# A change to a kernel

A Trainium2 kernel in raw Bass. Each change is traced through the code before it is run; then its result is given, and at the end why.

## The inputs

From the reference program:

~~~python
kernel_name = 'mk_conv_preact_d2_conv_nchw256_r4_c5e8cd'
~~~

The reference program's inputs, by name, type and shape:

~~~text
x: float32 [32, 64, 28, 28]
L0_conv_w1: float32 [256, 64, 3, 3]
L0_conv_bn1_scale: float32 [256]
L0_conv_bn1_bias: float32 [256]
L0_conv_bn1_mean: float32 [256]
L0_conv_bn1_var: float32 [256]
L0_conv_w2: float32 [256, 64, 3, 3]
L0_conv_bn2_scale: float32 [256]
L0_conv_bn2_bias: float32 [256]
L0_conv_bn2_mean: float32 [256]
L0_conv_bn2_var: float32 [256]
L0_conv_lambdas: float32 [4]
L1_conv_masks: float32 [8, 128, 128]
L1_conv_conv_w: float32 [1, 3, 7, 7]
L1_conv_in_gamma: float32 [64]
L1_conv_in_beta: float32 [64]
~~~

## The kernel

This version passes the check below. Parts that the changes do not touch are left out, as marked.

~~~python
from contextlib import ExitStack
import numpy as np
import concourse.bass as bass
from concourse import mybir
ALU = mybir.AluOpType
ACT = mybir.ActivationFunctionType
AX_X = mybir.AxisListType.X
F32 = mybir.dt.float32
BF16 = mybir.dt.bfloat16
F16 = mybir.dt.float16
P = 128
B, C, H, W = 32, 64, 28, 28
HW = H * W
HALF = HW // 2
RH = H // 2
NT = B // 2
G = 4
PW = W + 2
PAD = (H + 2) * PW
PADX = PAD + 32
KS = 5
CH = 4
CP = CH * W
NJ = H // CH
MB, MH, MW = 8, 128, 128
KW = 7
NCH = 3
EPS = 1e-5
ROUND = 1.5 * 2.0 ** 23
SHIFT = 2.0 ** 11
# ... lines 31 to 51 stand in the diff
    def __init__(self, h, off):
        self.known = isinstance(h, int)
        self.h, self.off = h, off
        self.t = h * 2 + off if off else h * 2
        self.half = h + off // 2 if off // 2 else h
        self.par = off % 2
    def runs(self):
        return not self.known or 0 <= self.t < NT
def wait(eng, sem, count):
    if isinstance(count, int) and count <= 0:
        return
    eng.wait_ge(sem, count)
UNITS = ["c2_0", "c1_0", "c2_1", "join", "c1_1", "y"]
SKEW = {"join": 0, "c1": 1, "c2": 2, "y": 3}
# ... lines 66 to 78 left out
def build(nc, x, w1, w2, par, scale1, masks, att_w, cst, sel, out):
# ... lines 80 to 86 left out
    with ctx:
        def sb(name, shape, dt):
            return ctx.enter_context(nc.sbuf_tensor(name, shape, dt))
        def sem(name):
            return ctx.enter_context(nc.semaphore(name))
# ... lines 92 to 101 left out
        S2 = sb("S2", [P, 2, 2, 2, PAD], BF16)
# ... lines 103 to 107 left out
        red = sb("red", [CP, NCH, NJ + 2, 4], F32)
# ... lines 109 to 130 left out
        cs = sb("cs", [P, K_N], F32)
        atw = sb("atw", [CH * KW, NCH * 3 * CH], F32)
        band = sb("band", [CP, NCH * 3 * CH, W], F32)
        prm = sb("prm", [P, Q_N], F32)
        pv = sb("pv", [P, 4], F32)
# ... lines 136 to 150 left out
        mh = sb("mh", [MW, MB, H], F32)
# ... lines 152 to 157 left out
        w1f = late(4, KS * 2 * P)
# ... lines 159 to 162 left out
        w1s = ctx.enter_context(nc.sbuf_tensor("w1s", [P, KS, 2 * P], F16))
        scale_s = ctx.enter_context(nc.sbuf_tensor("scale_s", [P, 2 * P], F16))
        w2s = ctx.enter_context(nc.sbuf_tensor("w2s", [P, 2, 9, 64], BF16))
        big = [ctx.enter_context(nc.psum_tensor(f"big{i}", [P, 2, 512], F32)) for i in range(3)]
        small = [ctx.enter_context(nc.psum_tensor(f"small{i}", [P, 512], F32)) for i in range(2)]
# ... lines 168 to 173 stand in the diff
        mix_ready, beta_ready, beta_sum = sem("mix_ready"), sem("beta_ready"), sem("beta_sum")
        mask_h, mask_hs, mask_hw, mask_mix, mask_turned, mask_rows = (
            sem(n) for n in ("mask_h", "mask_hs", "mask_hw", "mask_mix", "mask_turned", "mask_rows"))
        mask_stored, band_made, band_ready, half_ready = (
            sem(n) for n in ("mask_stored", "band_made", "band_ready", "half_ready"))
        stats1, stats2, stats3 = sem("stats1"), sem("stats2"), sem("stats3")
        local1, local2 = sem("local1"), sem("local2")
        group1, group2 = sem("group1"), sem("group2")
        mean1, mean2 = sem("mean1"), sem("mean2")
        steps1, steps2, steps3 = sem("steps1"), sem("steps2"), sem("steps3")
        var1, var2 = sem("var1"), sem("var2")
        rstd1, rstd2 = sem("rstd1"), sem("rstd2")
        rstd2_kept = sem("rstd2_kept")
        bias1 = sem("bias1")
        signed, joined, packed = sem("signed"), sem("joined"), sem("packed")
        spread = [sem(f"spread{i}") for i in range(2)]
        conv1_done, rounded1, whole1 = sem("conv1_done"), sem("rounded1"), sem("whole1")
        parted1, gated = sem("parted1"), sem("gated")
        conv2_done, rounded2, whole2, split = sem("conv2_done"), sem("rounded2"), sem("whole2"), sem("split")
        acc0_ready, y_done, y_added = sem("acc0_ready"), sem("y_done"), sem("y_added")
        block_relu, x1_ready = sem("block_relu"), sem("x1_ready")
        mask_bc = [sem(f"mask_bc{i}") for i in range(2)]
        u_ready, u_kept, diag_ready, turned, maxed, pooled = (
            sem(n) for n in ("u_ready", "u_kept", "diag_ready", "turned", "maxed", "pooled"))
        mask_col = sem("mask_col")
        att_done, sigm, att_stored = sem("att_done"), sem("sigm"), sem("att_stored")
        att_bc = [sem(f"att_bc{i}") for i in range(2)]
        o_ready, fin_relu, fin_added = sem("o_ready"), sem("fin_relu"), sem("fin_added")
        stored = [sem(f"stored{i}") for i in range(2)]
        def waits_apart(eng, a, *waits):
            if a.known:
                for s, count in waits:
                    wait(eng, s, count)
                return
            counts = [eng.to_reg(count) for _, count in waits]
            eng.wait_ge(cst_in, 16)
            for (s, _), count in zip(waits, counts):
                eng.wait_ge(s, count)
        block = ctx.enter_context(nc.Block())
        @block.sync
        def _(sp):
            def load_x(a):
                if not a.runs():
                    return
                waits_apart(sp, a, (x_in[a.par], a.half * 16))
                sp.dma_start(X[:, a.t, :], x_v[a.t]).then_inc(x_in[a.par], 16)
            def spread_signs(a):
                if not a.runs():
                    return
                waits_apart(sp, a, (packed, a.t * 2 + 2), (conv1_done, a.t * 2 - 2))
# ... lines 224 to 228 left out
                sp.dma_start(R[0:64, a.par, :, :], same).then_inc(spread[a.par], 16)
                sp.dma_start(R[64:P, a.par, :, :], moved).then_inc(spread[a.par], 16)
            def load_mask(a):
                if not a.runs():
                    return
                waits_apart(sp, a, (u_ready, a.t - 1))
                for i in range(2):
                    sp.dma_start(mask_b[64 * i:64 * i + 64, a.par, :],
                                 m_dram[a.t * 2 + i].partition_broadcast(64)).then_inc(mask_bc[a.par], 16)
            def store_attention(a):
                if a.par == 0 or not a.runs():
                    return
                waits_apart(sp, a, (sigm, a.half + 1))
                sp.dma_start(a_group[a.half], att_s[:, :]).then_inc(att_stored, 16)
            def load_attention(a):
                if not a.runs():
                    return
                waits_apart(sp, a, (att_stored, (a.half + 1) * 16), (o_ready, a.t - 1))
                for i in range(2):
                    sp.dma_start(att_b[64 * i:64 * i + 64, a.par, :],
                                 a_dram[a.t * 2 + i].partition_broadcast(64)).then_inc(att_bc[a.par], 16)
            def store_out(a):
                if not a.runs():
                    return
                waits_apart(sp, a, (fin_added, a.t + 1))
                sp.dma_start(out_v[a.t], o[:, a.t, :]).then_inc(stored[a.par], 16)
            def step(h, j):
                load_x(Pair(h, j + 2))
                load_mask(Pair(h, j - 3))
                store_attention(Pair(h, j - 5))
                if Pair(h, j - 5).par == 1:
                    load_attention(Pair(h, j - 6))
# ... lines 261 to 298 stand in the diff
                    pool.tensor_tensor(r1[:, bass.ds(a.t, 1)], ve1[:, a.par:a.par + 1], mhalf[:, 0:1],
                                       ALU.pow).then_inc(rstd1, 1)
            def power2(a):
# ... lines 302 to 308 left out
                waits_apart(pool, a, (rstd2, a.t + 1), (turned, a.t * 3 - 3))
                pool.tensor_scalar(diag[:, a.par, :], cs[:, K_ID:K_ID + P + 2], r2p[:, a.par:a.par + 1], 1.0,
                                   ALU.mult, ALU.mult).then_inc(diag_ready, 1)
                pool.tensor_copy(r2[:, bass.ds(a.t, 1)], r2p[:, a.par:a.par + 1]).then_inc(rstd2_kept, 1)
            def mask_column(a):
# ... lines 314 to 317 left out
                pool.tensor_copy(red[:, 2, 1:NJ + 1, 2 * a.par:2 * a.par + 2].rearrange("p j b -> p b j"),
                                 mT[:, bass.ds(a.t * 2, 2), :])\
                    .then_inc(mask_col, 1)
            def attend(a):
                if a.runs():
                    pool.wait_ge(u_kept, a.t + 1)
                    pool.wait_ge(att_bc[a.par], (a.half + 1) * 32)
                    pool.tensor_tensor(o[:, a.t, :], o[:, a.t, :], att_b[:, a.par, :], ALU.mult).then_inc(o_ready, 1)
            def add_x(a):
                if a.runs():
                    pool.wait_ge(block_relu, a.t + 1)
                    pool.tensor_tensor(X[:, a.t, :], X[:, a.t, :], acc0[:, a.par, :], ALU.add).then_inc(x1_ready, 1)
            def scale3(a):
                if not a.runs():
                    return
                waits_apart(pool, a, (stats3, a.t * 3 + 3), (fin_relu, a.t - 1))
                pool.tensor_copy(tmp3[:, 6:7], r2[:, bass.ds(a.t, 1)]).then_inc(steps3, 1)
                rstd = tmp3[:, 6:7]
                chain = [(tmp3[:, 0:1], mv3[:, a.par, 1:2], rstd, ALU.mult),
                         (tmp3[:, 1:2], tmp3[:, 0:1], rstd, ALU.mult),
                         (tmp3[:, 2:3], tmp3[:, 1:2], cs[:, K_EPS:K_EPS + 1], ALU.add),
# ... lines 339 to 343 left out
                for n, (dst, one, two, op) in enumerate(chain):
                    pool.wait_ge(steps3, a.t * CHAIN3 + n + 1)
                    pool.tensor_tensor(dst, one, two, op).then_inc(steps3, 1)
            def last_sum(a):
                if a.runs():
                    pool.wait_ge(fin_relu, a.t + 1)
                    pool.tensor_tensor(o[:, a.t, :], o[:, a.t, :], X[:, a.t, :], ALU.add)\
                        .then_inc(fin_added, 1)
            def step(h, j):
                add_x(Pair(h, j - 4))
                scale3(Pair(h, j - 7))
                power1(Pair(h, j))
                power2(Pair(h, j - 4))
# ... lines 357 to 373 stand in the diff
            act.wait_ge(w1_in, 16)
            act.activation(w1s[:, :, :].rearrange("p k o -> p (k o)"), w1f, ACT.Sign).then_inc(w1_signs, 1)
            act.wait_ge(scale_in, 16)
            act.activation(scale_s[:, :], scale_f, ACT.Sign).then_inc(w1_signs, 1)
            def sign_x(a):
                if not a.runs():
                    return
                act.wait_ge(mean1, a.t + 1)
                wait(act, joined, a.t)
                act.activation(signs[:, :], X[:, a.t, :], ACT.Sign, bias=nm1[:, a.par:a.par + 1]).then_inc(signed, 1)
            def pack_signs(a):
                if not a.runs():
                    return
                wait(act, cleared, 1)
                act.wait_ge(joined, a.t + 1)
                b = Pair(a.h, a.off - 1)
                if b.runs():
                    act.wait_ge(spread[b.par], (b.half + 1) * 32)
                for i in range(2):
                    first_at = PW + 1 + i * RH * PW
                    act.activation(E[:, first_at:first_at + RH * PW].rearrange("p (h w) -> p h w", w=PW)[:, :, 0:W],
                                   big[unit_slot("join")][:, i, 0:HALF].rearrange("p (h w) -> p h w", w=W),
                                   ACT.Copy).then_inc(packed, 1)
            def round_sums1(a, q):
                if not a.runs():
                    return
                act.wait_ge(conv1_done, a.t * 2 + q + 1)
                wait(act, whole1, a.t * 2 + q)
                act.activation(round1[:, :].rearrange("p (a n) -> p a n", a=2),
                               big[unit_slot(f"c1_{q}")][:, :, 0:HALF], ACT.Identity,
                               bias=cs[:, K_ROUND:K_ROUND + 1], scale=1.0 / IMG).then_inc(rounded1, 1)
                act.wait_ge(rounded1, a.t * 2 + q + 1)
                wait(act, gated, a.t * 4 + 2 * q - 2)
                act.activation(first[:, q, :], round1[:, :], ACT.Identity, bias=cs[:, K_ROUND + 1:K_ROUND + 2])\
                   .then_inc(whole1, 1)
            def round_sums2(a, i):
# ... lines 410 to 413 left out
                act.activation(round2[:, :].rearrange("p (a n) -> p a n", a=2),
                               big[unit_slot(f"c2_{i}")][:, :, 0:HALF], ACT.Identity,
                               bias=cs[:, K_ROUND:K_ROUND + 1]).then_inc(rounded2, 1)
                act.wait_ge(rounded2, a.t * 2 + i + 1)
                wait(act, y_done, a.t - 1)
                act.activation(RD[:, a.par, i, 0, :], round2[:, :], ACT.Identity,
                               bias=cs[:, K_ROUND + 1:K_ROUND + 2]).then_inc(whole2, 1)
            def start_sum(a):
# ... lines 422 to 425 left out
                act.activation(acc0[:, a.par, :], X[:, a.t, :], ACT.Identity, bias=b1[:, a.par:a.par + 1],
                               scale=r1[:, bass.ds(a.t, 1)]).then_inc(acc0_ready, 1)
            def relu_block(a):
                if a.runs():
                    act.wait_ge(y_added, a.t + 1)
                    act.activation(acc0[:, a.par, :], acc0[:, a.par, :], ACT.Relu).then_inc(block_relu, 1)
            def keep_u(a):
# ... lines 433 to 435 left out
            def sigmoid(a):
# ... lines 437 to 441 left out
            def last_relu(a):
                if not a.runs():
                    return
                act.wait_ge(steps3, (a.t + 1) * CHAIN3)
                act.activation(o[:, a.t, :], o[:, a.t, :], ACT.Relu, bias=bi3[:, a.par:a.par + 1],
                               scale=sc3[:, a.par:a.par + 1]).then_inc(fin_relu, 1)
            def step(h, j):
                relu_block(Pair(h, j - 4))
                round_sums2(Pair(h, j - 2), 0)
                round_sums1(Pair(h, j - 1), 0)
                sign_x(Pair(h, j))
                sigmoid(Pair(h, j - 5))
                last_relu(Pair(h, j - 7))
                round_sums2(Pair(h, j - 2), 1)
                round_sums1(Pair(h, j - 1), 1)
# ... lines 457 to 472 stand in the diff
                for i in range(2):
                    dve.bn_stats(bnst[:, n, i, :], src[:, HALF * i:HALF * (i + 1)]).then_inc(chain, 1)
                waits_apart(dve, a, (chain, a.t * 2 + 2))
                dve.bn_aggr(mv[:, a.par, :], bnst[:, n, :, :]).then_inc(done, 1)
            def stats_x(a):
                if not a.runs():
                    return
                waits_apart(dve, a, (x_in[a.par], (a.half + 1) * 16), (local1, a.t), (group1, a.t - 1),
                            (var1, a.t - 1))
                stats_of(a, 0, X[:, a.t, :], stats1, local1, mv1)
            def group_terms(a, n, mv, nm, ps, group, mean, chain, ve, var):
                dve.wait_ge(group, a.t + 1)
                dve.tensor_scalar(nm, ps[:, 0:1], -1.0, None, ALU.mult).then_inc(mean, 1)
                dve.tensor_scalar(tmp[:, n:n + 1], ps[:, 1:2], EPS, None, ALU.add).then_inc(chain, 1)
                dve.wait_ge(mean, a.t + 1)
                dve.tensor_tensor(dm[:, n:n + 1], mv[:, a.par, 0:1], nm, ALU.add).then_inc(chain, 1)
                dve.wait_ge(chain, a.t * 2 + 2)
                dve.scalar_tensor_tensor(ve[:, a.par:a.par + 1], dm[:, n:n + 1], dm[:, n:n + 1], tmp[:, n:n + 1],
                                         ALU.mult, ALU.add).then_inc(var, 1)
            def terms1(a):
                if not a.runs():
                    return
                wait(dve, signed, a.t - 1)
                wait(dve, rstd1, a.t - 1)
                wait(dve, bias1, a.t - 1)
                wait(dve, var1, a.t)
                group_terms(a, 0, mv1, nm1[:, a.par:a.par + 1], small[1], group1, mean1, steps1, ve1, var1)
            def make_bias1(a):
                if not a.runs():
                    return
                dve.wait_ge(rstd1, a.t + 1)
                if a.known and a.t == 0:
                    dve.wait_ge(beta_ready, 1)
                wait(dve, acc0_ready, a.t - 1)
                dve.scalar_tensor_tensor(b1[:, a.par:a.par + 1], nm1[:, a.par:a.par + 1],
                                         r1[:, bass.ds(a.t, 1)], beta[:, :], ALU.mult, ALU.add)\
                   .then_inc(bias1, 1)
            def gates(a, q):
# ... lines 511 to 525 left out
            def split_sums(a, i):
# ... lines 527 to 532 left out
            def finish_block(a):
# ... lines 534 to 539 left out
                dve.tensor_tensor(both, y, both, ALU.add).then_inc(y_added, 1)
            def stats_x1(a):
                if not a.runs():
                    return
                waits_apart(dve, a, (x1_ready, a.t + 1), (local2, a.t), (group2, a.t - 1), (var2, a.t - 1))
                stats_of(a, 1, X[:, a.t, :], stats2, local2, mv2)
            def terms2(a):
# ... lines 547 to 551 left out
            def make_u(a):
# ... lines 553 to 557 left out
                dve.scalar_tensor_tensor(u[:, a.par, :], X[:, a.t, :], nm2[:, bass.ds(a.t, 1)],
                                         mask_b[:, a.par, :], ALU.add, ALU.mult).then_inc(u_ready, 1)
            def reduce_chunks(a, n):
# ... lines 561 to 566 left out
                dst = [red[:, c, 1 + j0:1 + j0 + nj, 2 * a.par:2 * a.par + 2] for c in range(2)]
                dve.tensor_reduce(dst[1], ps[:, :, 0:P].rearrange("p j (i c) -> p j i c", i=2), AX_X, ALU.max)\
                   .then_inc(maxed, 1)
                dve.tensor_copy(dst[0], ps[:, :, P:P + 2]).then_inc(pooled, 1)
# ... lines 571 to 577 stand in the diff
                dve.bn_aggr(mv3[:, a.par, :], bnst[:, 2, :, :]).then_inc(stats3, 1)
            def step(h, j):
                reduce_chunks(Pair(h, j - 5), 1)
                reduce_chunks(Pair(h, j - 5), 2)
                stats_x(Pair(h, j))
                stats_o(Pair(h, j - 7))
                terms1(Pair(h, j))
                stats_x1(Pair(h, j - 4))
                split_sums(Pair(h, j - 2), 0)
                make_bias1(Pair(h, j - 1))
                gates(Pair(h, j - 1), 0)
                terms2(Pair(h, j - 4))
                make_u(Pair(h, j - 4))
                split_sums(Pair(h, j - 2), 1)
                reduce_chunks(Pair(h, j - 4), 0)
                gates(Pair(h, j - 1), 1)
                finish_block(Pair(h, j - 3))
            n_prep = [0]
            def link(ins):
                n_prep[0] += 1
# ... lines 598 to 605 stand in the diff
                dve.tensor_tensor(shf[:, :], prm[:, Q_BIAS:Q_BIAS + 4], tmp[:, :], ALU.subtract)\
                   .then_inc(bn1_ready, 1)
            def thresholds():
                dve.wait_ge(bn1_ready, 1)
                link(dve.scalar_tensor_tensor(near[:, :], inv[:, 0:2], -1.0, inv[:, 0:2], ALU.mult, ALU.max))
                link(dve.tensor_scalar(ainv[:, :], near[:, :], 1e-30, None, ALU.max))
                link(dve.reciprocal(near[:, :], ainv[:, :]))
                link(dve.scalar_tensor_tensor(at_near[:, :], shf[:, 0:2], -1.0, near[:, :], ALU.mult, ALU.mult))
                link(dve.tensor_scalar(near[:, :], at_near[:, :], REACH, -REACH, ALU.min, ALU.max))
                link(dve.tensor_scalar(near[:, :], near[:, :], ROUND, ROUND, ALU.add, ALU.subtract))
                link(dve.tensor_tensor(at_near[:, :], near[:, :], ainv[:, :], ALU.mult))
                link(dve.tensor_tensor(at_near[:, :], at_near[:, :], shf[:, 0:2], ALU.add))
                link(dve.tensor_scalar(at_near[:, :], at_near[:, :], 0.0, None, ALU.is_gt))
                link(dve.scalar_tensor_tensor(thr[:, :], near[:, :], 0.5, at_near[:, :], ALU.add, ALU.subtract))
            def sign_weights():
                dve.wait_ge(cst_in, 16)
                dve.tensor_copy(join_w[:, :], cs[:, K_JOIN:K_JOIN + P]).then_inc(join_ready, 1)
                dve.wait_ge(w1_signs, 2)
                for s in range(KS):
                    dve.tensor_tensor(w1t[:, s, :], w1s[:, s, :], scale_s[:, :], ALU.mult).then_inc(w1_ready, 1)
            def mix_scales():
                dve.wait_ge(bn1_ready, 1)
                link(dve.tensor_tensor(kap[:, :], shf[:, 2:4], prm[:, Q_LAM:Q_LAM + 2], ALU.mult))
                dve.tensor_tensor(kaps[:, :], kap[:, 0:1], kap[:, 1:2], ALU.add).then_inc(beta_sum, 1)
                link(dve.tensor_tensor(alpha[:, 0:1], inv[:, 3:4], prm[:, Q_LAM + 1:Q_LAM + 2], ALU.mult))
                link(dve.tensor_scalar(alpha[:, 1:2], inv[:, 2:3], prm[:, Q_LAM:Q_LAM + 1], -SHIFT,
                                       ALU.mult, ALU.mult))
                link(dve.tensor_copy(part[:, 0, :], alpha[:, :]))
                link(dve.tensor_tensor(rest[:, 0, :], alpha[:, :], part[:, 0, :], ALU.subtract))
                link(dve.tensor_copy(part[:, 1, :], rest[:, 0, :]))
                link(dve.tensor_tensor(rest[:, 1, :], rest[:, 0, :], part[:, 1, :], ALU.subtract))
# ... lines 637 to 643 stand in the diff
                                          part[:, n, kind:kind + 1], None, ALU.mult).then_inc(mix_ready, 1)
                dve.wait_ge(beta_sum, 2)
                dve.tensor_copy(beta[:, :], small[0][:, 0:1]).then_inc(beta_ready, 1)
            def scale_w2():
                dve.wait_ge(w2_signs, 1)
# ... lines 649 to 658 stand in the diff
                dve.tensor_copy(mhw[:, 0, :], ps[:, 0, :]).then_inc(mask_hs, 1)
                dve.tensor_copy(mhw[:, MB + 1, :], ps[:, MB - 1, :]).then_inc(mask_hs, 1)
                dve.wait_ge(mask_hs, 4)
                n_r = B // MB
                m_v = mT[:, :, :].rearrange("p (b r) j -> p b r j", r=n_r)
                for r in range(n_r):
# ... lines 665 to 670 left out
                    dve.scalar_tensor_tensor(m_v[:, :, r, :], mhw[:, lo + 1:lo + 1 + MB, :], hi_w, mlo[:, :, :],
                                             ALU.mult, ALU.add).then_inc(mask_mix, 1)
# ... lines 673 to 677 left out
            def band_work():
                dve.wait_ge(band_made, 1)
                n = NCH * 3 * CH
                for i in range(2):
# ... lines 682 to 707 stand in the diff
                pe.wait_ge(local, a.t + 1)
                pe.matmul(ps[:, 0:2], cs[:, K_PAIR:K_PAIR + P], mv[:, a.par, :], start=True, stop=True)\
                  .then_inc(group, 1)
            def after_sigmoid(a):
                off = a.step - 5
# ... lines 713 to 715 left out
            def stats_x(a):
                if not a.runs():
                    return
                b = Pair(a.h, a.off - 5)
                if b.runs():
                    pe.wait_ge(pooled, b.t * 3 + 2)
                wait(pe, var1, a.t)
                group_stats(a, mv1, local1, small[1], group1)
            def stats_x1(a):
                if not a.runs():
                    return
                b = Pair(a.h, a.off - 1)
# ... lines 728 to 734 stand in the diff
                back, other = found
                kind = other.split("_")[0]
                b = Pair(h, j - back - SKEW[kind])
                if kind == "c1":
                    pe.wait_ge(parted1, b.t * 2 + int(other[-1]) + 1)
                elif kind == "c2":
                    pe.wait_ge(split, b.t * 2 + int(other[-1]) + 1)
                elif kind == "join":
                    pe.wait_ge(packed, b.t * 2 + 2)
                else:
                    pe.wait_ge(y_added, b.t + 1)
            def join(h, j):
                a = Pair(h, j - SKEW["join"])
                if not a.runs():
                    return
                free_big("join", h, j)
                pe.wait_ge(signed, a.t + 1)
                if a.known and a.t == 0:
                    pe.wait_ge(join_ready, 1)
                for hh in range(2):
                    mm = pe.matmul(big[unit_slot("join")][:, hh, 0:HALF], join_w[:, :],
                                   signs[:, HALF * hh:HALF * (hh + 1)], start=True, stop=True)
                mm.then_inc(joined, 1)
            def window(row0, dy, dx, src):
                at = (row0 + dy) * PW + dx
                return bass.AP(src.tensor, src.offset + at, [list(src.ap[0]), [PW, RH], [1, W]])
            def conv1(h, j, q):
                a = Pair(h, j - SKEW["c1"])
                if not a.runs():
                    return
                free_big(f"c1_{q}", h, j)
                pe.wait_ge(spread[a.par], (a.half + 1) * 32)
                acc = big[unit_slot(f"c1_{q}")]
                taps = [(1, 0, 0), (1, 0, 1), (1, 0, 2), (0, 2, 0), (0, 2, 2)]
                for hh in range(2):
                    for s, (copy, dy, dx) in enumerate(taps):
                        mm = pe.matmul(acc[:, hh, 0:HALF], w1t[:, s, q * P:(q + 1) * P],
# ... lines 772 to 783 stand in the diff
                    if hh == 1:
                        between()
                    for t in range(9):
                        for q in range(2):
                            mm = pe.matmul(acc[64 * q:64 * q + 64, hh, 0:HALF], w2t[:, q, t, :],
# ... lines 789 to 799 stand in the diff
                    for m in range(6):
                        for i in range(2):
                            mm = pe.matmul(acc[64 * i:64 * i + 64, hh, 0:HALF], wa[:, m // 3, m % 3, :],
                                           RD[:, a.par, i, m // 3, HALF * hh:HALF * (hh + 1)],
                                           start=(m == 0), stop=(m == 5))
                mm.then_inc(y_done, 1)
            def turn(a, n):
# ... lines 807 to 812 left out
                elif n == 1:
                    b = Pair(a.h, a.off + 4)
                    if b.runs():
                        pe.wait_ge(var1, b.t + 1)
# ... lines 817 to 824 left out
            def attention(a):
# ... lines 826 to 830 left out
                if b.runs():
                    pe.wait_ge(var1, b.t + 1)
# ... lines 833 to 838 left out
            def step(h, j):
# ... lines 840 to 854 left out
            def resize_mask():
                pe.wait_ge(mask_in, 16)
                for b in range(MB):
                    mm = pe.matmul(small[0][:, b * H:(b + 1) * H], mfull[:, b, :], cs[:, K_RH:K_RH + H],
                                   start=True, stop=True)
                mm.then_inc(mask_h, 1)
            def resize_mask_w():
                pe.wait_ge(mask_hs, 1)
                for k in range(CH):
                    mm = pe.matmul(small[1][0:CP, 0:MB * NJ], cs[:, K_RW + CP * k:K_RW + CP * (k + 1)],
                                   mh[:, :, k:H:CH], start=(k == 0), stop=(k == CH - 1))
                mm.then_inc(mask_hw, 1)
            def band_matrices():
                pe.wait_ge(att_in, 32)
                n = NCH * 3 * CH
                for w in range(W):
                    mm = pe.matmul(small[w // RH][0:CP, (w % RH) * n:(w % RH + 1) * n],
                                   selz[:, w, :], atw[:, :], start=True, stop=True)
                mm.then_inc(band_made, 1)
            def turn_mask():
                pe.wait_ge(mask_mix, 8)
# ... lines 876 to 909 stand in the diff
    kernel = max(inv, f(1.0))
    at = (np.arange(n_out, dtype=f) + f(0.5)) * inv - f(0.5)
    w = np.maximum(f(0), f(1) - np.abs(at[None, :] - np.arange(n_in, dtype=f)[:, None]) / kernel)
    return (w / w.sum(axis=0, keepdims=True)).astype(f)
def constants():
    cst = np.zeros((P, K_N), np.float32)
    cst[:, K_ID:K_ID + P] = np.eye(P)
    ch = np.arange(P)
    for i in range(2):
        cst[64 * i:64 * i + 64, K_MEAN + i] = 1.0 / C
    cst[:, K_PAIR:K_PAIR + P] = 0.5 * (ch[:, None] // 2 == ch[None, :] // 2)
    cst[:, K_FOLD:K_FOLD + P] = ch[:, None] % 64 == ch[None, :] % 64
    cst[:, K_SEL:K_SEL + 64] = ch[:, None] % 64 == ch[None, :64]
    cst[:, K_RH:K_RH + H] = resize_weights(MH, H)
    for k in range(CH):
        cst[:, K_RW + CP * k + W * k:K_RW + CP * k + W * (k + 1)] = resize_weights(MW, W)
    cst[:, K_JOIN:K_JOIN + P] = cst[:, K_FOLD:K_FOLD + P] * np.where(ch < 64, IMG, 1.0)[:, None]
    cst[:, K_ROUND], cst[:, K_ROUND + 1], cst[:, K_EPS] = ROUND, -ROUND, EPS
    cst[:, K_SCALE] = np.where(ch < 64, 1.0 / SHIFT, 1.0)
# ... lines 929 to 933 left out
def kernel(x, L0_conv_w1, L0_conv_bn1_scale, L0_conv_bn1_bias, L0_conv_bn1_mean, L0_conv_bn1_var, L0_conv_w2,
# ... lines 935 to 946 left out
    prm = np.zeros((P, Q_N), np.float32)
# ... lines 948 to 952 left out
    prm[:, Q_GAMMA] = np.tile(np.asarray(L1_conv_in_gamma), 2)
    prm[:, Q_BETA] = np.tile(np.asarray(L1_conv_in_beta), 2)
# ... lines 955 to 962 left out
    cst, sel = constants()
# ... lines 964 to 974 left out
~~~

## The check

Each version is built for the chip and then run in the instruction-level simulator with its race detector on. The run must end, and the outputs must be finite and agree with the reference within bounds. A version can fail by a data race, a semaphore race, a deadlock, NaN or inf, wrong values, a read of memory that it has not written, or a refusal by the build. The simulator fills memory that was never written with NaN and refuses most reads of bytes that still belong to an earlier tile. The race detector takes semaphore waits and drains, with what follows from them, as order. Queue order serves between TensorE's matmuls and transposes, except in the row-tile case below; on another engine it does not order a compute instruction's write after an earlier compute instruction's read, whatever the distance. It also counts as data races, when nothing orders them, two engines on one PSUM bank and 32-partition quadrant, reads included; two matmuls from different row tiles of one tiling mode into one bank and quadrant; and two Pool instructions in which different Q7 cores both read or both write the same 16 partitions, the cores being counted from each operand's start partition. A wait on an engine's compute instruction covers its earlier compute instructions. Most reads of SBUF or PSUM bytes last written under another tensor's name are refused, padding included.

## Change 1, to the kernel above

~~~diff
--- before.py
+++ after.py
@@ -31,21 +31,23 @@
 IMG = 2046.0
 REACH = 600.0
 SELECTED = 5.0
-K_ID = 0
+K_PAIR = 0
+K_JOIN = K_PAIR + P
+K_ROUND = K_JOIN + P
+K_EPS = K_ROUND + 2
+K_FIRST = K_EPS + 1
+K_ID = K_FIRST
 K_MEAN = K_ID + P
-K_PAIR = K_MEAN + 2
-K_FOLD = K_PAIR + P
+K_FOLD = K_MEAN + 2
 K_SEL = K_FOLD + P
 K_RH = K_SEL + 64
 K_RW = K_RH + H
 K_SCALE = K_RW + CH * CP
-K_JOIN = K_SCALE + 1
-K_ROUND = K_JOIN + P
-K_EPS = K_ROUND + 2
-K_N = K_EPS + 1
+K_N = K_SCALE + 1
 Q_SCALE, Q_BIAS, Q_MEAN, Q_VAR, Q_LAM, Q_GAMMA, Q_BETA, Q_N = 0, 4, 8, 12, 16, 18, 19, 20
 LAST_SKEW = 7
 STEPS = NT + LAST_SKEW
+CLEARED = 5
 CHAIN3 = 9
 FIRST_LOOP = 10
 class Pair:
@@ -168,6 +170,7 @@
         x_in = [sem(f"x_in{i}") for i in range(2)]
         w1_in, w2_in, par_in, cst_in, mask_in, att_in = (
             sem(n) for n in ("w1_in", "w2_in", "par_in", "cst_in", "mask_in", "att_in"))
+        cst_rest = sem("cst_rest")
         w1_signs, w1_ready, join_ready = sem("w1_signs"), sem("w1_ready"), sem("join_ready")
         w2_signs, w2_ready, scale_in = sem("w2_signs"), sem("w2_ready"), sem("scale_in")
         cleared, prep, prep_pow, bn1_ready = sem("cleared"), sem("prep"), sem("prep_pow"), sem("bn1_ready")
@@ -261,38 +264,53 @@
                     load_attention(Pair(h, j - 5))
                 store_out(Pair(h, j - 7))
                 spread_signs(Pair(h, j))
+            load_x(Pair(0, 0))
             sp.dma_start(w1f, w1).then_inc(w1_in, 16)
-            load_x(Pair(0, 0))
-            sp.dma_start(cs[:, :], cst).then_inc(cst_in, 16)
             load_x(Pair(0, 1))
             sp.dma_start(w2f, w2).then_inc(w2_in, 16)
-            for k in range(2):
+            for k in range(3):
                 step(0, k)
             for g in range(2):
                 sp.wait_ge(mask_rows, g + 1)
                 sp.dma_start(m_dram.rearrange("(g b) (j n) -> g (b j) n", g=2, n=CP)[g], mR[:, g, :])\
                   .then_inc(mask_stored, 16)
             sp.wait_ge(mask_stored, 32)
-            for k in range(2, FIRST_LOOP):
+            for k in range(3, FIRST_LOOP):
                 step(k // 2, k % 2)
             with sp.Fori(FIRST_LOOP // 2, (NT - 2) // 2) as h:
                 step(h, 0)
                 step(h, 1)
-            for k in range(NT - 2, STEPS):
-                step(k // 2, k % 2)
+            for k in range(NT - 2, NT + 1):
+                step(0, k)
+            load_mask(Pair(0, 14))
+            store_out(Pair(0, 10))
+            load_mask(Pair(0, 15))
+            for pair in (13, 15):
+                store_attention(Pair(0, pair))
+                load_attention(Pair(0, pair - 1))
+                load_attention(Pair(0, pair))
+                if pair == 13:
+                    store_out(Pair(0, 11))
+            for t in range(12, NT):
+                store_out(Pair(0, t))
             for i in range(2):
                 sp.wait_ge(stored[i], NT // 2 * 16)
         @block.gpsimd
         def _(pool):
             pool.memset(mhalf[:, :], -0.5).then_inc(half_ready, 1)
             pool.memset(E[:, :], 0.0).then_inc(cleared, 1)
-            pool.memset(S2[:, :, :, :, :], 0.0).then_inc(cleared, 1)
-            pool.memset(red[:, :, :, :], 0.0).then_inc(cleared, 1)
             pool.wait_ge(half_ready, 1)
             pool.wait_ge(prep, 1)
             pool.tensor_tensor(rs[:, :], pv[:, :], mhalf[:, :], ALU.pow).then_inc(prep_pow, 1)
-            pool.wait_ge(cst_in, 16)
-            pool.wait_ge(cleared, 3)
+            def clear_borders():
+                flat = S2[:, :, :, :, :].rearrange("p a i q n -> p (a i q) n")
+                inside = flat[:, :, 2 * PW - 1:2 * PW + 1]
+                sides = bass.AP(inside.tensor, inside.offset, [list(inside.ap[0]), list(inside.ap[1]),
+                                                               [PW, H - 1], [1, 2]])
+                pool.memset(flat[:, :, 0:PW + 1], 0.0).then_inc(cleared, 1)
+                pool.memset(flat[:, :, PAD - PW - 1:PAD], 0.0).then_inc(cleared, 1)
+                pool.memset(sides, 0.0).then_inc(cleared, 1)
+                pool.memset(red[:, :, :, :], 0.0).then_inc(cleared, 1)
             def power1(a):
                 if a.runs():
                     pool.wait_ge(var1, a.t + 1)
@@ -357,17 +375,28 @@
                 mask_column(Pair(h, j - 4))
                 last_sum(Pair(h, j - 7))
                 attend(Pair(h, j - 6))
-            for k in range(FIRST_LOOP):
+            step(0, 0)
+            clear_borders()
+            pool.wait_ge(cst_rest, 16)
+            pool.wait_ge(cleared, CLEARED)
+            for k in range(1, FIRST_LOOP):
                 step(k // 2, k % 2)
             with pool.Fori(FIRST_LOOP // 2, NT // 2) as h:
                 step(h, 0)
                 step(h, 1)
-            for k in range(NT, STEPS):
-                step(k // 2, k % 2)
+            step(NT // 2, 0)
+            for stage, t in ((add_x, 13), (add_x, 14), (power2, 13), (mask_column, 13), (scale3, 10), (last_sum, 10),
+                             (power2, 14), (attend, 11), (add_x, 15), (mask_column, 14), (power2, 15),
+                             (mask_column, 15), (scale3, 11), (last_sum, 11), (attend, 12), (attend, 13),
+                             (scale3, 12), (scale3, 13), (last_sum, 12), (last_sum, 13), (attend, 14), (attend, 15),
+                             (scale3, 14), (scale3, 15), (last_sum, 14), (last_sum, 15)):
+                stage(Pair(0, t))
         @block.scalar
         def _(act):
             act.dma_start(prm[:, :], par).then_inc(par_in, 16)
+            act.dma_start(cs[:, 0:K_FIRST], cst[:, 0:K_FIRST]).then_inc(cst_in, 16)
             act.dma_start(scale_f, scale1.partition_broadcast(P)).then_inc(scale_in, 16)
+            act.dma_start(cs[:, K_FIRST:K_N], cst[:, K_FIRST:K_N]).then_inc(cst_rest, 16)
             act.dma_start(mfull, masks.rearrange("b h w -> h b w")).then_inc(mask_in, 16)
             act.dma_start(selz, sel).then_inc(att_in, 16)
             act.dma_start(atw[:, :], att_w).then_inc(att_in, 16)
@@ -457,16 +486,26 @@
                 pack_signs(Pair(h, j))
                 start_sum(Pair(h, j - 2))
                 keep_u(Pair(h, j - 4))
-            step(0, 0)
+            sign_x(Pair(0, 0))
+            pack_signs(Pair(0, 0))
+            sign_x(Pair(0, 1))
             act.wait_ge(w2_in, 16)
             act.activation(w2s[:, :, :, :].rearrange("p q t o -> p (q t o)"), w2f, ACT.Sign).then_inc(w2_signs, 1)
-            for k in range(1, FIRST_LOOP):
+            round_sums1(Pair(0, 0), 0)
+            pack_signs(Pair(0, 1))
+            round_sums1(Pair(0, 0), 1)
+            for k in range(2, FIRST_LOOP):
                 step(k // 2, k % 2)
             with act.Fori(FIRST_LOOP // 2, NT // 2) as h:
                 step(h, 0)
                 step(h, 1)
-            for k in range(NT, STEPS):
-                step(k // 2, k % 2)
+            step(NT // 2, 0)
+            for stage, t, *unit in (
+                    (relu_block, 13), (relu_block, 14), (round_sums2, 15, 0), (keep_u, 13), (start_sum, 15),
+                    (last_relu, 10), (round_sums2, 15, 1), (keep_u, 14), (sigmoid, 13), (relu_block, 15),
+                    (last_relu, 11), (keep_u, 15), (sigmoid, 15), (last_relu, 12), (last_relu, 13), (last_relu, 14),
+                    (last_relu, 15)):
+                stage(Pair(0, t), *unit)
         @block.vector
         def _(dve):
             def stats_of(a, n, src, chain, done, mv):
@@ -571,7 +610,7 @@
             def stats_o(a):
                 if not a.runs():
                     return
-                waits_apart(dve, a, (o_ready, a.t + 1), (steps3, (a.t - 1) * CHAIN3))
+                waits_apart(dve, a, (o_ready, a.t + 1), (stats3, a.t * 3), (steps3, (a.t - 1) * CHAIN3))
                 for i in range(2):
                     dve.bn_stats(bnst[:, 2, i, :], o[:, a.t, HALF * i:HALF * (i + 1)]).then_inc(stats3, 1)
                 waits_apart(dve, a, (stats3, a.t * 3 + 2))
@@ -598,8 +637,6 @@
                 ins.then_inc(prep, 1)
                 dve.wait_ge(prep, n_prep[0])
             def scales():
-                dve.wait_ge(par_in, 16)
-                link(dve.tensor_scalar(pv[:, :], prm[:, Q_VAR:Q_VAR + 4], EPS, None, ALU.add))
                 dve.wait_ge(prep_pow, 1)
                 link(dve.tensor_tensor(inv[:, :], prm[:, Q_SCALE:Q_SCALE + 4], rs[:, :], ALU.mult))
                 link(dve.tensor_tensor(tmp[:, :], prm[:, Q_MEAN:Q_MEAN + 4], inv[:, :], ALU.mult))
@@ -637,7 +674,6 @@
                 link(dve.tensor_copy(part[:, 2, :], rest[:, 1, :]))
                 link(dve.tensor_scalar(g5[:, :], prm[:, Q_GAMMA:Q_GAMMA + 2], SELECTED, None, ALU.mult))
             def mix_weights():
-                dve.wait_ge(cst_in, 16)
                 for kind in range(2):
                     for n in range(3):
                         dve.tensor_scalar(wa[:, kind, n, :], cs[:, K_SEL:K_SEL + 64],
@@ -649,10 +685,11 @@
                 dve.tensor_scalar(w2t[:, :, :, :].rearrange("p q t o -> p (q t o)"),
                                   w2s[:, :, :, :].rearrange("p q t o -> p (q t o)"),
                                   cs[:, K_SCALE:K_SCALE + 1], None, ALU.mult).then_inc(w2_ready, 1)
-            def mask_work():
+            def keep_mask_h():
                 dve.wait_ge(mask_h, 1)
                 dve.tensor_copy(mh[:, :, :].rearrange("p b h -> p (b h)"), small[0][:, 0:MB * H])\
                    .then_inc(mask_hs, 1)
+            def mask_work():
                 dve.wait_ge(mask_hw, 1)
                 ps = small[1][0:CP, 0:MB * NJ].rearrange("p (b j) -> p b j", j=NJ)
                 dve.tensor_copy(mhw[:, 1:MB + 1, :], ps).then_inc(mask_hs, 1)
@@ -682,26 +719,44 @@
                     dve.tensor_copy(band[:, :, RH * i:RH * (i + 1)],
                                     small[i][0:CP, 0:RH * n].rearrange("p (w c) -> p c w", c=n))\
                        .then_inc(band_ready, 1)
+            dve.wait_ge(par_in, 16)
+            dve.tensor_scalar(pv[:, :], prm[:, Q_VAR:Q_VAR + 4], EPS, None, ALU.add).then_inc(prep, 1)
+            n_prep[0] += 1
+            stats_x(Pair(0, 0))
+            terms1(Pair(0, 0))
+            sign_weights()
+            stats_x(Pair(0, 1))
+            terms1(Pair(0, 1))
             scales()
-            step(0, 0)
-            sign_weights()
             thresholds()
+            keep_mask_h()
+            scale_w2()
+            dve.wait_ge(cleared, CLEARED)
+            gates(Pair(0, 0), 0)
             mix_scales()
+            gates(Pair(0, 0), 1)
+            dve.wait_ge(cst_rest, 16)
             mix_weights()
-            scale_w2()
+            make_bias1(Pair(0, 0))
             mask_work()
-            dve.wait_ge(cleared, 3)
-            step(0, 1)
+            band_work()
             keep_mask_rows()
             step(1, 0)
-            band_work()
             for k in range(3, FIRST_LOOP):
                 step(k // 2, k % 2)
             with dve.Fori(FIRST_LOOP // 2, NT // 2) as h:
                 step(h, 0)
                 step(h, 1)
-            for k in range(NT, STEPS):
-                step(k // 2, k % 2)
+            step(NT // 2, 0)
+            for stage, t, *unit in (
+                    (reduce_chunks, 12, 1), (reduce_chunks, 12, 2), (stats_o, 10), (finish_block, 14), (stats_x1, 13),
+                    (terms2, 13), (make_u, 13), (split_sums, 15, 0), (stats_x1, 14), (reduce_chunks, 13, 0),
+                    (reduce_chunks, 13, 1), (reduce_chunks, 13, 2), (split_sums, 15, 1), (terms2, 14), (make_u, 14),
+                    (finish_block, 15), (stats_o, 11), (reduce_chunks, 14, 0), (reduce_chunks, 14, 1),
+                    (reduce_chunks, 14, 2), (stats_x1, 15), (terms2, 15), (make_u, 15), (reduce_chunks, 15, 0),
+                    (reduce_chunks, 15, 1), (reduce_chunks, 15, 2), (stats_o, 12), (stats_o, 13), (stats_o, 14),
+                    (stats_o, 15)):
+                stage(Pair(0, t), *unit)
         @block.tensor
         def _(pe):
             def group_stats(a, mv, local, ps, group):
@@ -728,7 +783,10 @@
                 if b.runs():
                     pe.wait_ge(pooled, b.t * 3 + 3)
                 group_stats(a, mv2, local2, small[0], group2)
-            def free_big(name, h, j):
+            def free_big(name, h, j, freed=None):
+                if freed:
+                    pe.wait_ge(*freed)
+                    return
                 found = unit_before(2 * h + j if isinstance(h, int) else None, name)
                 if not found:
                     return
@@ -772,12 +830,12 @@
                                        window(RH * hh, dy, dx, R[:, a.par, copy, :]),
                                        start=(s == 0), stop=(s == KS - 1))
                 mm.then_inc(conv1_done, 1)
-            def conv2(h, j, i, between=lambda: None):
+            def conv2(h, j, i, between=lambda: None, freed=None):
                 a = Pair(h, j - SKEW["c2"])
                 if not a.runs():
                     between()
                     return
-                free_big(f"c2_{i}", h, j)
+                free_big(f"c2_{i}", h, j, freed)
                 pe.wait_ge(gated, a.t * 4 + 3 + i)
                 acc = big[unit_slot(f"c2_{i}")]
                 for hh in range(2):
@@ -789,11 +847,11 @@
                                            window(RH * hh, t // 3, t % 3, S2[:, a.par, i, q, :]),
                                            start=(t == 0), stop=(t == 8))
                 mm.then_inc(conv2_done, 1)
-            def mix(h, j):
+            def mix(h, j, freed=None):
                 a = Pair(h, j - SKEW["y"])
                 if not a.runs():
                     return
-                free_big("y", h, j)
+                free_big("y", h, j, freed)
                 pe.wait_ge(split, a.t * 2 + 2)
                 acc = big[unit_slot("y")]
                 for hh in range(2):
@@ -876,34 +934,56 @@
                 for g in range(2):
                     pe.matmul(small[g][0:CP, 0:CP], mT[:, 16 * g:16 * g + 16, :].rearrange("p b j -> p (b j)"),
                               cs[0:CP, K_ID:K_ID + CP], start=True, stop=True).then_inc(mask_turned, 1)
+            def pair(t, skew):
+                a = Pair(0, t)
+                a.step = t + skew
+                return a
             pe.wait_ge(cst_in, 16)
-            step(0, 0)
+            stats_x(pair(0, 0))
+            join(0, 0)
+            stats_x(pair(1, 0))
+            pe.wait_ge(cst_rest, 16)
+            resize_mask()
+            pe.wait_ge(w1_ready, KS)
+            conv1(0, 1, 0)
+            join(0, 1)
+            conv1(0, 1, 1)
+            pe.wait_ge(mask_hs, 1)
             pe.wait_ge(beta_sum, 1)
             pe.matmul(small[0][:, 0:1], cs[:, K_FOLD:K_FOLD + P], kaps[:, :], start=True, stop=True)\
               .then_inc(beta_sum, 1)
+            pe.wait_ge(var1, 2)
+            resize_mask_w()
             pe.wait_ge(beta_ready, 1)
-            resize_mask()
-            pe.wait_ge(var1, 1)
-            resize_mask_w()
-            pe.wait_ge(w1_ready, KS)
             pe.wait_ge(mask_hs, 4)
-            step(0, 1)
-            pe.wait_ge(var1, 2)
+            band_matrices()
+            pe.wait_ge(band_ready, 2)
             turn_mask()
             pe.wait_ge(w2_ready, 1)
             pe.wait_ge(mask_rows, 2)
             step(1, 0)
-            pe.wait_ge(var1, 3)
-            band_matrices()
-            pe.wait_ge(band_ready, 2)
             pe.wait_ge(mix_ready, 6)
             for k in range(3, FIRST_LOOP):
                 step(k // 2, k % 2)
             with pe.Fori(FIRST_LOOP // 2, NT // 2) as h:
                 step(h, 0)
                 step(h, 1)
-            for k in range(NT, STEPS):
-                step(k // 2, k % 2)
+            step(NT // 2, 0)
+            mix(0, 17, freed=(y_added, 14))
+            conv2(0, 17, 0)
+            stats_x1(pair(13, 4))
+            conv2(0, 17, 1, freed=(y_added, 15))
+            for n in range(3):
+                turn(pair(13, 4), n)
+            stats_x1(pair(14, 4))
+            mix(0, 18)
+            attention(pair(13, 5))
+            for n in range(3):
+                turn(pair(14, 4), n)
+            stats_x1(pair(15, 4))
+            for n in range(3):
+                turn(pair(15, 4), n)
+            attention(pair(15, 5))
 def resize_weights(n_in, n_out):
     f = np.float32
     inv = f(1.0) / f(n_out / n_in)
~~~

### Trace

1. Hunks, in order.
- K_* columns are re-laid: K_PAIR 0, K_JOIN 128, K_ROUND 256, K_EPS 258, K_FIRST = K_ID = 259. CLEARED = 5.
- New semaphore `cst_rest`.
- SP: x0 is loaded before w1, three steps run before the mask store, and the tail is by hand.
- Pool: S2 is cleared on its borders only, after step(0,0). Tail by hand.
- ACT: `cs` arrives in two DMAs. Start and tail by hand.
- DVE: `stats_o` gains a wait, two waits leave, `pv` moves out, start and tail are by hand.
- PE: `freed` arguments, start and tail by hand, the banks of `small` and `big` in a new order.

2. Can a column of `cs` be read before its DMA? Columns 0..258 hold PAIR, JOIN, ROUND, EPS and are signalled by `cst_in`. PE waits for it first, DVE in `sign_weights`. ACT's K_ROUND read follows `conv1_done`, hence PE's wait. Pool's K_EPS follows `stats3`, hence DVE. In the rest, K_RH and later reads follow PE's `pe.wait_ge(cst_rest, 16)`, K_SEL follows DVE's, and K_ID in `power2` follows Pool's. `scale_w2` reads K_SCALE before DVE's own `cst_rest` wait, but `keep_mask_h` just before waits `mask_h`, which `resize_mask` increments after PE's `cst_rest` wait. Ordered by consequence.

3. Do the border memsets cover all that conv2 reads outside the image? PW = 30, PAD = 900. Top: 0..30. Bottom: 869..899. Sides: base 59, step 30, 27 pairs: 59,60 then 89,90 and finally 839,840. Row r's right pad is 30r+29 and row r+1's left pad 30r+30; r = 1 gives 59,60, r = 27 gives 839,840, and 869 is in the bottom block. The pattern has a partition dim, [900, 8], [30, 27], [1, 2]. Each pad byte is written. The interior rests on `gates`, whose lines are left out; conv2 waits `gated` to 4t+3+i.

4. Count of `cleared`: E 1, top 2, bottom 3, sides 4, red 5. That is CLEARED. DVE waits 5 before `gates(0,0)`, Pool before step 1. `clear_borders` stands behind Pool's `power1(0)`, which needs `var1` 1 from DVE's `terms1(0)`; that stands ahead of DVE's `cleared` wait. No cycle.

5. DVE start: does `scales` overwrite `tmp` that `terms1(1)` still reads? The last read is the `scalar_tensor_tensor` of `terms1(1)`. The `prep_pow` wait does not cover it. But the first `link` writes `inv` and then waits `prep` 2, an increment of a later DVE instruction, which covers earlier ones; the write to `tmp` follows. For prep: `pv` gives 1 with `n_prep` 1, so the counts agree. `terms1(1)` itself waits `var1` 1 before reusing `tmp` and `dm`; `stats_x(1)` waits `local1` 1 before reusing `bnst`.

6. Start as a cycle hunt. PE: stats 0, join 0, stats 1, resize_mask, conv1 q0, join 1, conv1 q1. q1 shares its bank with q0 if unit slots go round the three tensors, so it would wait `parted1` 1 from `gates(0,0)`. That needs `mask_h` (already issued), `w2_signs` (ACT after `sign_x(1)`, which needs `joined` 1 and `mean1` 2) and `round_sums1(0,0)`. All stand earlier. `gates(0,1)` needs `round_sums1(0,1)`, which follows `pack_signs(1)`, needing `joined` 2 and `spread[0]` 32. SP issued that spread in step(0,0). It closes.

7. `small` at the start. small[0]: resize_mask, copied under `mask_hs` 1; the beta matmul waits for 1; band waits `beta_ready`. small[1]: group1(1) is read by `terms1(1)`, and `resize_mask_w` waits `var1` 2; band waits `mask_hs` 4 (1 + 3 copies). Band writes 14*36 = 504 columns, within 512. `turn_mask` waits `band_ready` 2, step(1,0) waits `mask_rows` 2. DVE's order mask_work, band_work, keep_mask_rows is the same as PE's.

8. SP step(0,2) now precedes the mask store and issues `load_x` of pair 4. Could that overwrite a staging view? `w1f = late(4, KS * 2 * P)` has 1280 values and may lie in X from pair 4; the body of `late` is left out. Step(0,1) ended in `spread_signs(1)`, waiting `packed` 4, whose ACT instructions come after both w1 Sign activations. A wait on an engine's compute instruction covers its earlier compute instructions, so w1f is already read. A view from pair 4 with 1280 values would fill all 784 of that pair, leaving it no second tenant. Pair 5 is loaded after `mask_stored` 32, which follows band and turn.

9. The same step waits `packed` 6 in `spread_signs(2)`. Does that need the mask store? `pack_signs(2)` is in ACT step(1,0), and PE step(1,0) waits `mask_rows`, incremented by DVE and not by SP. The first load_mask is at step 3. No cycle.

10. PE tail, big slots. y(13) was last in its slot in trip 16. mix(14) waits `y_added` 14: y(13) read. conv2(15,1) then comes after y(14) rather than before it and waits `y_added` 15: right. mix(15) calls `free_big` with the old order in mind, so it might miss conv2(15,1); its own `split` a.t*2+2 = 32 covers that read. conv2(15,0) uses the other slot, last held by pair 14.

11. PE tail, small. stats_x1(13) waits `pooled` 39, (14) 42, (15) 45. The `var1` waits in `turn` n=1 and `attention` suggest small[1]; turn(14) has step 18, so `after_sigmoid` looks at pair 13, whose attention precedes it. turn(14,0) over group2(14) should follow `make_u(14)`, thus `terms2(14)`; those wait lines are left out.

12. Tail coverage. Through trip 16: add_x to 12, stats_o to 9, finish_block to 13, split to 14, sigmoid to 11. The lists carry 13..15, 10..15, 14 and 15, pair 15, pairs 13 and 15. SP stores 10, 11, 12..15. Nothing is missing.

13. Tail cycles. stats_o(10) needs attend(10) of Pool step 16. finish_block(14) needs mix(14), then add_x(14), power2(13), scale3(10), last_relu(10), last_sum(10), store_out(10), then load_mask(15) before make_u(15). stats_o(11) needs attend(11), after power2(14), after terms2(14), which stands before it on DVE. scale3(11) follows power2(15): terms2(15) needs add_x(15), which needs finish_block(15) and relu_block(15), reached after sigmoid(13) and attention(13). store_out(11) precedes store_attention(15); last_sum(11) needs no attention of 15. attend(14) needs load_attention(14), waiting `o_ready` 13. Acyclic.

14. Tight repeats: stats_o(13) right after stats_o(12) rewrites `bnst[:, 2]`; the new `(stats3, a.t * 3)` = 39 covers bn_aggr(12). scale3(13) after scale3(12) rewrites `tmp3[:, 6:7]`; the reads shown of it come early in the chain, and each later link waits on `steps3`. scale3(14) waits `fin_relu` 13 before `sc3[:, 0]`.

15. Weighing: no fault was followed to an end. If the staging views lie in X, the riskiest new access is `load_x` of pair 4 before the mask store, closed by `(packed, a.t * 2 + 2)` in step(0,1); next is mix(15) behind conv2(15,1), closed by `split` 32. Residual risk is in the left-out bodies of `turn`, `attention` and `gates`. The forecast is a pass.

Verdict before the run: it passes the check (chance of passing: 84 in 100).

### Result

The version passed the check.

## Why change 1 passed

A near version failed with a semaphore race:

~~~text
SemaphoreRace: PE (I-2932) waits for semaphore $105 cst_in >= 16, which can be met by Activation (I-1064) (incremented it to 16) and also by Activation (I-1066) (incremented it to 32): on hardware the wait may pass after either.
~~~

From that version to this one:

~~~diff
--- before.py
+++ after.py
@@ -171,4 +171,5 @@
         w1_in, w2_in, par_in, cst_in, mask_in, att_in = (
             sem(n) for n in ("w1_in", "w2_in", "par_in", "cst_in", "mask_in", "att_in"))
+        cst_rest = sem("cst_rest")
         w1_signs, w1_ready, join_ready = sem("w1_signs"), sem("w1_ready"), sem("join_ready")
         w2_signs, w2_ready, scale_in = sem("w2_signs"), sem("w2_ready"), sem("scale_in")
@@ -377,5 +378,5 @@
             step(0, 0)
             clear_borders()
-            pool.wait_ge(cst_in, 32)
+            pool.wait_ge(cst_rest, 16)
             pool.wait_ge(cleared, CLEARED)
             for k in range(1, FIRST_LOOP):
@@ -396,5 +397,5 @@
             act.dma_start(cs[:, 0:K_FIRST], cst[:, 0:K_FIRST]).then_inc(cst_in, 16)
             act.dma_start(scale_f, scale1.partition_broadcast(P)).then_inc(scale_in, 16)
-            act.dma_start(cs[:, K_FIRST:K_N], cst[:, K_FIRST:K_N]).then_inc(cst_in, 16)
+            act.dma_start(cs[:, K_FIRST:K_N], cst[:, K_FIRST:K_N]).then_inc(cst_rest, 16)
             act.dma_start(mfull, masks.rearrange("b h w -> h b w")).then_inc(mask_in, 16)
             act.dma_start(selz, sel).then_inc(att_in, 16)
@@ -610,5 +611,5 @@
                 if not a.runs():
                     return
-                waits_apart(dve, a, (o_ready, a.t + 1), (steps3, (a.t - 1) * CHAIN3))
+                waits_apart(dve, a, (o_ready, a.t + 1), (stats3, a.t * 3), (steps3, (a.t - 1) * CHAIN3))
                 for i in range(2):
                     dve.bn_stats(bnst[:, 2, i, :], o[:, a.t, HALF * i:HALF * (i + 1)]).then_inc(stats3, 1)
@@ -735,5 +736,5 @@
             mix_scales()
             gates(Pair(0, 0), 1)
-            dve.wait_ge(cst_in, 32)
+            dve.wait_ge(cst_rest, 16)
             mix_weights()
             make_bias1(Pair(0, 0))
@@ -942,5 +943,5 @@
             join(0, 0)
             stats_x(pair(1, 0))
-            pe.wait_ge(cst_in, 32)
+            pe.wait_ge(cst_rest, 16)
             resize_mask()
             pe.wait_ge(w1_ready, KS)
~~~

The place that broke in the near version was the split load of `cs`. Both halves now start from the Activation queue, and PE must read the first, through `pe.wait_ge(cst_in, 16)`, without the second.

In the near version both transfers ended in `.then_inc(cst_in, 16)`, and Pool, DVE and PE each had a wait for 32. The message names the pair: the PE wait for 16 "can be met by Activation (I-1064)" and "also by Activation (I-1066)". A total of 16 did not say which half had landed.

The passing version gives the second half its own semaphore: `act.dma_start(cs[:, K_FIRST:K_N], cst[:, K_FIRST:K_N]).then_inc(cst_rest, 16)`. The three waits for 32 became waits for 16 on `cst_rest`. `cst_in` now has one transfer behind it, so 16 can mean only that one.

The message states the checker's rule. The Trainium skill's DMA page gives the chip's reason: a transfer's engines finish independently, so two transfers in flight on one semaphore can fill each other's count. It asks for one semaphore per in-flight slot. Stale columns on a chip are possible; not run.

The near diff also adds `(stats3, a.t * 3)`, which keeps `bnst[:, 2, i, :]` from being rewritten before the previous `bn_aggr` has read it. The message says nothing of that wait.

The trace in hindsight. The forecast was right. Step 2 decided it for the columns: it put 0 to 258 under `cst_in` and the rest under `cst_rest`, and found a wait ahead of each reader it listed. It did not ask whether two transfers might share a count, the fault that the near version shows. Step 14 recounts correctly: 39 is three increments for each of pairs 0 to 12.

Step 8 guessed the size and place of `late`; step 6 rested on unseen `unit_slot` and `gates`, step 10 on unseen slots, step 11 on unseen `turn` and `attention` lines. The pass settles those doubts for the checker alone.

To carry over. When one load is split into two transfers that may be in flight together, check that each has its own semaphore if any engine waits for the first alone; a partial count on a shared one does not tell which landed.
